# A change to a kernel

A Trainium2 kernel in raw Bass. Each change is traced through the code before it is run; then its result is given, and at the end why.

## The inputs

From the reference program:

~~~python
kernel_name = 'mk_gps_d1_gnn_r8_762b44'
~~~

The reference program's inputs, by name, type and shape:

~~~text
x: float32 [6250, 256]
src: int32 [100000]
dst: int32 [100000]
L0_gnn_fc1_w: float32 [256, 256]
L0_gnn_attn_l1: float32 [8, 32]
L0_gnn_attn_r1: float32 [8, 32]
L0_gnn_bias1: float32 [256]
L0_gnn_fc2_w: float32 [256, 256]
L0_gnn_attn_l2: float32 [1, 256]
L0_gnn_attn_r2: float32 [1, 256]
L0_gnn_bias2: float32 [256]
L0_gnn_wb0: float32 [256, 256]
L0_gnn_bb0: float32 [256]
L0_gnn_wb1: float32 [256, 512]
L0_gnn_bb1: float32 [256]
L0_mix_w_qkv: float32 [256, 768]
L0_mix_b_qkv: float32 [768]
L0_mix_norm_g: float32 [256]
L0_mix_norm_b: float32 [256]
L0_mix_w_fc1: float32 [256, 768]
L0_mix_b_fc1: float32 [768]
L0_mix_w_fc2: float32 [768, 256]
L0_mix_b_fc2: float32 [256]
L0_ffn_gate_w: float32 [256, 8]
L0_ffn_gate_b: float32 [8]
L0_ffn_w1: float32 [8, 256, 1024]
L0_ffn_b1: float32 [8, 1024]
L0_ffn_w2: float32 [8, 1024, 256]
L0_ffn_b2: float32 [8, 256]
~~~

## The kernel

This version passes the check below. Parts that the changes do not touch are left out, as marked.

~~~python
from contextlib import ExitStack
import concourse.bass as bass
from concourse import mybir
F32 = mybir.dt.float32
I32 = mybir.dt.int32
U32 = mybir.dt.uint32
BF16 = mybir.dt.bfloat16
ALU = mybir.AluOpType
ACT = mybir.ActivationFunctionType
AX = mybir.AxisListType.X
P = 128
N, D = 6250, 256
NODES_T = 125
NT = N // NODES_T
E = 100000
ET = -(-E // P)
ROWS = 112
RT = 7
ET_PAD = ROWS * RT
# ... lines 20 to 25 stand in the diff
WIN = P + 2
ROW_E = P + WIN
H1, D1 = 8, 32
BIG = 1e30
PAD_DST = 1000000
EPS = 1e-5
HIDDEN = 3 * D
EXPERTS, FF = 8, 1024
CAP = -(-5 * N // (4 * EXPERTS))
SLOTS = 1000
XROWS = EXPERTS * SLOTS + N
assert NODES_T * NT == N and ET + NT - 1 <= BATCHES * GROUP and ET < ET_PAD and CAP <= SLOTS and BATCHES % 2 == 0
class Memory:
    pass
class Chain:
    def __init__(self, eng, sem, turn=0, per_turn=0, base=0):
        self.eng, self.sem, self.turn, self.per_turn, self.base, self.n = eng, sem, turn, per_turn, base, 0
    def done(self, ins):
        ins.then_inc(self.sem, 1)
        self.n += 1
        return self.n
    def wait(self, n=None):
        n = self.n if n is None else n
        self.eng.wait_ge(self.sem, self.turn * self.per_turn + (self.base + n))
    def wait_apart(self, hold):
        self.wait()
        self.eng.sem_inc(hold, 1)
    def close(self):
        assert self.n == self.per_turn, (self.n, self.per_turn)
        return self.base + self.n
# ... lines 56 to 59 left out
def over_pairs(eng, body, ring=2):
    pairs = NT // 2
    assert NT % 2 == 0 and pairs % ring == 1
    with eng.Fori(0, pairs // ring) as i:
        for u in range(ring):
            body(i * ring + u, u, i, True)
    body(pairs - 1, 0, pairs // ring, False)
def place(u, i, ring, n, ahead=0):
    return (u + ahead) % n, i * (ring // n) + (u + ahead) // n
def of_pair(dram, p):
    return dram[bass.ds(p * 2 * NODES_T, 2 * NODES_T), :].rearrange("(k p) d -> p k d", p=NODES_T)
def build_steps(nc, m):
    with ExitStack() as scope:
        ei = sb(nc, scope, "ei", [ROWS, RT, ROW_E], I32)
# ... lines 74 to 76 left out
        last = sb(nc, scope, "last", [ROWS, RT])
# ... lines 78 to 83 left out
        edge_i = sb(nc, scope, "edge_i", [P, RT], I32)
        node_t = sb(nc, scope, "node_t", [P, RT])
        node_i = sb(nc, scope, "node_i", [P, RT], I32)
        base = sb(nc, scope, "base", [P, RT])
        rows = sb(nc, scope, "rows", [P, RT, ROW_E])
# ... lines 89 to 102 left out
        gathered = m.sem("rows_of_steps_gathered")
# ... lines 104 to 112 left out
        with nc.Block() as block:
            @block.gpsimd
            def _(pool):
# ... lines 116 to 121 left out
                pool.affine_select(out=m.ident[:, :], in_=m.ident[:, :], compare_op=ALU.not_equal, fill=1.0,
# ... lines 123 to 135 left out
                for c in range(RT):
                    pool.indirect_dma_start(
                        out=rows[:, c, :], out_offset=None, in_=m.edge_tab[:, :],
                        in_offset=bass.IndirectOffsetOnAxis(ap=edge_i[:, c:c + 1].bitcast(U32), axis=0),
                    ).then_inc(gathered, 16)
            @block.sync
            def _(sp):
                nonlocal n_loads
                sp.wait_ge(padded, 3)
                for t in range(RT):
                    full = rows_of(t)
                    first = t * ROWS
                    sp.dma_start(ei[0:full, t, 0:P],
                                 bass.AP(tensor=m.src.tensor, offset=first * P, ap=[[P, full], [1, P]])
                                 ).then_inc(loaded, 16)
                    lo = 1 if t == 0 else 0
                    sp.dma_start(ei[lo:full, t, P:ROW_E],
                                 bass.AP(tensor=m.dst.tensor, offset=(first + lo) * P - 1,
                                         ap=[[P, full - lo], [1, WIN]])).then_inc(loaded, 16)
# ... lines 155 to 178 left out
                sp.dma_start(m.node_tab[:, :], m.step_node[0:STEPS].rearrange("(a b) -> a b", a=1)).then_inc(stored, 16)
                sp.dma_start(m.cont_dl[:, :], bass.AP(tensor=m.step_cont.tensor, offset=0,
                                                      ap=[[0, H1], [GROUP, BATCHES + 2]])).then_inc(stored, 16)
# ... lines 182 to 189 left out
            def _(dve):
                me = Chain(dve, own)
# ... lines 192 to 215 left out
                dve.wait_ge(gathered, 16 * RT)
                for c in range(RT):
                    me.done(dve.tensor_scalar(dl[:, c, :], rows[:, c, P + 1:ROW_E - 1], base[:, c:c + 1], -1.0,
                                              ALU.subtract, ALU.max))
                me.done(dve.tensor_tensor(flag[:, :, :], rows[:, :, P + 1:ROW_E], rows[:, :, P:ROW_E - 1], ALU.not_equal))
# ... lines 221 to 245 left out
            def _(pe):
                pe.wait_ge(consts, 8)
                pe.wait_ge(gathered, 16 * RT)
                pe.wait_ge(flags_made, 1)
                for q in range(2 * RT):
# ... lines 251 to 254 left out
                    pe.transpose(tp[q % 4][:, 0:w], (rows[0:w, c, 0:P], dl[0:w, c, :])[q % 2],
                                 m.ident[0:w, 0:w]).then_inc(turned, 1)
def fold_weights(nc, m):
    with ExitStack() as scope:
# ... lines 259 to 272 left out
        folded = m.sem("weights_folded")
# ... lines 274 to 285 left out
        with nc.Block() as block:
            @block.sync
            def _(sp):
                nonlocal loads
                def load(to, frm):
                    nonlocal loads
                    sp.dma_start(to, frm).then_inc(loaded, 16)
                    loads += 1
                for k, name in enumerate(["L0_gnn_fc1_w", "L0_gnn_wb0", "L0_gnn_fc2_w"]):
                    load(raw[:, :, k * D:k * D + D], m.io[name].rearrange("(r p) c -> p r c", p=P))
                load(raw[:, :, 3 * D:5 * D], m.io["L0_gnn_wb1"].rearrange("(r p) c -> p r c", p=P))
                load(wqkv[:, :, :], m.io["L0_mix_w_qkv"].rearrange("(r p) c -> p r c", p=P))
                for k, name in enumerate(["L0_gnn_attn_l1", "L0_gnn_attn_r1", "L0_gnn_attn_l2", "L0_gnn_attn_r2"]):
                    load(att[:, :, k], m.io[name].rearrange("h d -> (h d)").rearrange("(r p) -> p r", p=P))
                for k, name in enumerate(["L0_gnn_bias1", "L0_gnn_bias2", "L0_ffn_gate_b"]):
                    w = EXPERTS if k == 2 else D
                    to = m.gate_bb[:, :] if k == 2 else m.bias_b[:, k, :]
                    load(to, m.io[name].rearrange("(a b) -> a b", a=1).to_broadcast([P, w]))
                for k, name in enumerate(["L0_gnn_bb0", "L0_gnn_bb1", "L0_mix_b_fc2"]):
                    load(m.brow[:, k, :], m.io[name].rearrange("(a b) -> a b", a=1))
                load(m.brow[:, 3:6, :], m.io["L0_mix_b_qkv"].rearrange("(a k b) -> a k b", a=1, k=3))
                load(m.gate_w[:, :, :], m.io["L0_ffn_gate_w"].rearrange("(r p) c -> p r c", p=P))
# ... lines 308 to 315 left out
            def _(pe):
# ... lines 317 to 321 left out
                pe.wait_ge(folded, 1)
# ... lines 323 to 327 left out
                ins.then_inc(folded, 1)
            @block.vector
            def _(dve):
                me = Chain(dve, own)
# ... lines 332 to 344 left out
                dve.sem_inc(folded, 1)
# ... lines 346 to 348 left out
                dve.wait_ge(folded, 2)
# ... lines 350 to 354 left out
def project_nodes(nc, m):
    with ExitStack() as scope:
# ... lines 357 to 382 left out
        with nc.Block() as block:
            @block.sync
            def _(sp):
                def load(i):
                    for u in range(2):
                        t = i * 2 + u
                        sp.wait_ge(x_used, t + 1)
                        sp.dma_start(xt[:, u, :], m.x[bass.ds(t * NODES_T, NODES_T), :]).then_inc(x_in[u], 16)
# ... lines 391 to 397 left out
                load(0)
                with nc.sync.Fori(0, NT // 2 - 1) as i:
                    load(i + 1)
# ... lines 401 to 406 left out
            def _(pool):
# ... lines 408 to 410 left out
                with nc.gpsimd.Fori(0, NT) as t:
# ... lines 412 to 414 left out
            def _(dve):
# ... lines 416 to 421 left out
                with nc.vector.Fori(0, NT // 2) as i:
                    me = Chain(dve, own, i, 8)
                    for u in range(2):
# ... lines 425 to 427 left out
                        me.wait_apart(m.hold)
# ... lines 429 to 442 left out
            def _(pe):
# ... lines 444 to 469 left out
                with nc.tensor.Fori(0, NT // 2 - 1) as i:
# ... lines 471 to 477 left out
            def _(act):
                def take_turned(t, u, fill):
                    act.wait_ge(xT_done, t + 1)
                    act.wait_ge(xn_sent[u], 32 * fill + 32)
# ... lines 482 to 497 left out
                with nc.scalar.Fori(0, NT // 2 - 1) as i:
# ... lines 499 to 510 left out
def mixer_attention(nc, m):
    with ExitStack() as scope:
# ... lines 513 to 532 left out
        with nc.Block() as block:
# ... lines 534 to 580 left out
            def _(dve):
                me = Chain(dve, own)
# ... lines 583 to 630 left out
def mixer(nc, m):
    W = 2 * NODES_T
    with ExitStack() as scope:
# ... lines 634 to 650 left out
        used = m.sem("mix_in_used")
# ... lines 652 to 665 left out
        with nc.Block() as block:
            @block.sync
            def _(sp):
                def load(p, u):
                    at = bass.ds(p * W, W)
                    sp.wait_ge(used, p + 1)
                    sp.dma_start(xn[:, u], m.xn_d[at, :].rearrange("(k p) d -> p k d", p=NODES_T)).then_inc(inn[u], 16)
                    sp.dma_start(xT[:, u], m.xT_d[bass.ds(p * 2 * P, 2 * P), :].rearrange("(k p) d -> p k d", p=P)
                                 ).then_inc(inn[u], 16)
                def turn(p, u, i, more):
                    if more:
                        load(p + 1, 1 - u)
                load(0, 0)
# ... lines 679 to 688 left out
            def _(dve):
                dve.sem_inc(used, 2)
                for u in range(2):
                    dve.sem_inc(sent[u], 16)
                def normalise(me, p, u):
# ... lines 694 to 697 left out
                    dve.sem_inc(used, 1)
# ... lines 699 to 702 left out
                    me.wait_apart(m.hold)
# ... lines 704 to 713 left out
                def turn(p, u, i, more):
                    me = Chain(dve, own, p, 10 if more else 2, start.n if more else start.n + 8 * (pairs - 1))
# ... lines 716 to 727 left out
                start = Chain(dve, own)
# ... lines 729 to 735 left out
            def _(pe):
                def attend(u, fill):
                    pe.wait_ge(inn[u], 32 * fill + 32)
# ... lines 739 to 792 left out
                    act.dma_start(of_pair(m.mix_d, p), o[:, u]).then_inc(sent[u], 16)
                take_turned(0)
                over_pairs(nc.scalar, turn)
def convolve(nc, m, name, heads, width, table, er, acc, degree):
    H, C = heads, width + 1
    W = H * C + (1 if degree else 0)
    ROW = H * C + H
    R = GROUP * H
    folded = H == 1
# ... lines 802 to 809 stand in the diff
        hot = t("hot", [P, GROUP, NODES_T])
        parts = t("parts", [NODES_T, NT, 3, H], BF16)
        rest = t("rest", [NODES_T, 2, NT, H])
        er_s = t("er_s", [NODES_T, 2, GROUP, 3, H], BF16)
        z = t("z", [P, GROUP, H])
        under = t("under", [P, GROUP, H])
        lz = t("lz", [P, GROUP, H])
        fw = t("fw", [R, P])
        top = t("top", [R, P])
        bw = t("bw", [R, P])
        of_row = t("of_row", [R, GROUP])
        of_head = t("of_head", [R, H])
        ends = t("ends", [R, GROUP, 2])
        run = t("run", [H, 2 * GROUP])
        met = t("met", [H, 2, 2 * GROUP + 2])
        spread = t("spread", [H, 2, GROUP, H])
        fall = t("fall", [H, 1])
        ln_scale = t("ln_scale", [H, NODES_T])
        scale = t("scale", [NODES_T, H])
        ex = t("ex", [P, GROUP, H]) if folded else ps(nc, scope, f"{name}_pX", [P, GROUP, H])
        wr = t("wr", [P, 2, CHUNK, W]) if not folded else None
        pE = ps(nc, scope, f"{name}_pE")
        pT = ps(nc, scope, f"{name}_pT")
        pS = ps(nc, scope, f"{name}_pS")
        pA = [ps(nc, scope, f"{name}_pA{k}") for k in range(4)]
        pB = pT[:, P:P + R]
        pL, pI = pT[0:H, 2 * P:2 * P + 2 * GROUP], pT[0:R, 2 * P + 64:2 * P + 66]
# ... lines 837 to 843 stand in the diff
        ends_ready, ends_met, spread_ready, starts_done = s("ends_ready"), s("ends_met"), s("spread_ready"), s("starts_done")
        sel_ready, sel_done, scale_ready = s("sel_ready"), s("sel_done"), s("scale_ready")
        t_ready, ex_ready, wr_ready = s("t_ready"), s("ex_ready"), s("wr_ready")
# ... lines 847 to 860 stand in the diff
                def load_dl(n, u):
                    sp.dma_start(dl_b[:, u, :],
                                 m.step_dl[bass.ds(n * GROUP, GROUP), :].rearrange("(a s) e -> a (s e)", a=1)
                                 .to_broadcast([NODES_T, GE])).then_inc(loaded[u], 16)
                def load_flags(n, u):
                    frm = m.step_flag[bass.ds(n * GROUP, GROUP), 0:H, :].rearrange("s h e -> (s h) e") if H == H1 else \
                        m.step_flag[bass.ds(n * GROUP, GROUP), 0, :]
                    sp.dma_start(flags[:, u, :], frm).then_inc(flags_in[u], 16)
                for n in range(2):
# ... lines 870 to 880 left out
                with nc.sync.Fori(0, BATCHES // 2 - 2) as i:
                    for u in range(2):
                        b = i * 2 + u
                        sp.wait_ge(hotT_ready, b + 3)
                        load_dl(b + 4, u)
                        sp.wait_ge(scans_done, b + 2)
                        load_flags(b + 3, 1 - u)
                sp.wait_ge(scans_done, LAST - 1)
                load_flags(LAST, LAST % 2)
                if degree:
                    sp.wait_ge(zeroed, 16)
            @block.gpsimd
# ... lines 893 to 899 stand in the diff
                                pool.wait_ge(agg_done, free * GROUP + (q + 1) * CHUNK)
                            else:
                                pool.wait_ge(wr_ready, free * QS + (q + 1))
                            pool.sem_inc(m.hold, 1)
                        if q == 0:
                            pool.wait_ge(idx_ready, n + 1)
                            pool.sem_inc(m.hold, 1)
# ... lines 907 to 927 stand in the diff
                        act.copy(er_s[:, par, k:k + 1].rearrange("p a c h -> p a (c h)"),
                                 parts[:, bass.ds(j, 1)].rearrange("p a c h -> p a (c h)")).then_inc(er_ready, 1)
                def one_hot_nodes(me, par, fill):
                    act.wait_ge(loaded[par], fill * 16 + 16)
                    me.done(act.activation(dl_b[:, par, :], dl_b[:, par, :], ACT.Abs, bias=m.lane[0:NODES_T, :],
                                           scale=-1.0))
                    me.wait()
                    act.activation(hotT[:, :], dl_b[:, par, :], ACT.Relu, bias=m.ones[0:NODES_T, 0:1], scale=-1.0
                                   ).then_inc(hotT_ready, 1)
                def one_hot_edges(me, n, q):
                    if folded:
                        return
                    part = hot[:, q * CHUNK:(q + 1) * CHUNK, :]
                    for k in range(q * CHUNK, (q + 1) * CHUNK):
                        me.done(act.activation(hot[:, k, :], m.iota[:, :], ACT.Abs,
                                               bias=m.dl_all[:, bass.ds(n * GROUP + k, 1)], scale=-1.0))
                    me.wait()
                    act.activation(part, part, ACT.Relu, bias=m.ones[:, 0:1], scale=-1.0).then_inc(hot_ready, 1)
                def exps(n):
                    act.wait_ge(sel_done, n + 1)
                    act.activation(scale[:, :], pS[0:NODES_T, 0:H], ACT.Exp).then_inc(scale_ready, 1)
                    act.wait_ge(t_ready, n + 1)
# ... lines 950 to 990 stand in the diff
                    dve.scalar_tensor_tensor(lz[:, :, :], z[:, :, :], 0.2, z[:, :, :], ALU.mult, ALU.max).then_inc(lz_ready, 1)
                def row_forward(me, n, par, fill):
                    dve.wait_ge(flags_in[par], fill * 16 + 16)
                    dve.wait_ge(lzT_done, n + 1)
                    me.forward = me.done(dve.tensor_tensor_scan(fw[:, :], flags[:, par, 0:P], pT[0:R, 0:P], -BIG,
                                                                ALU.add, ALU.max))
                def row_backward(me, par):
                    me.wait(me.forward)
                    me.back = me.done(dve.tensor_tensor_scan(top[:, ::-1], flags[:, par, P:0:-1], fw[:, ::-1], -BIG,
# ... lines 1000 to 1005 left out
                def link_forward(me, n, par):
                    dve.wait_ge(ends_met, n + 1)
                    me.linked = me.done(dve.tensor_tensor_scan(run[:, :], m.link_tab[0:H, bass.ds(n * (2 * GROUP), 2 * GROUP)],
                                                               pL, met[:, par, 0:1], ALU.add, ALU.max))
                def link_backward(me, n, par):
                    me.wait(me.linked)
                    me.met = me.done(dve.tensor_tensor_scan(
                        met[:, par, 2 * GROUP:0:-1],
                        m.link_back[0:H, bass.ds(n * (2 * GROUP), 2 * GROUP)], run[:, ::-1], -BIG, ALU.add, ALU.max))
                def spread_ends(me, par):
                    me.wait(me.met)
                    got = met[:, par, :]
                    for d in range(2):
                        ins = dve.tensor_tensor(
                            spread[:, d], m.ident[0:H, 0:H].rearrange("a (k h) -> a k h", k=1).to_broadcast([H, GROUP, H]),
                            got[:, 3 * d:3 * d + 2 * GROUP - 1:2].rearrange("a (k h) -> a k h", h=1).to_broadcast([H, GROUP, H]),
                            ALU.mult)
                        ins.then_inc(spread_ready, 1)
                def carry_over(me, par):
                    me.fell = me.done(dve.tensor_tensor(fall[:, :], met[:, par, 0:1], met[:, par, 1:2], ALU.subtract))
                    me.done(dve.tensor_copy(met[:, 1 - par, 0:1], run[:, 2 * GROUP - 1:2 * GROUP]))
                def carry_scale(me, n):
                    me.wait(me.fell)
                    dve.tensor_scalar(ln_scale[:, :], m.iota[0:H, :], m.cont_dl[0:H, bass.ds(n, 1)], fall[:, 0:1],
                                      ALU.is_equal, ALU.mult).then_inc(sel_ready, 1)
                def whole_forward(me, n, par):
                    dve.wait_ge(starts_done, n + 1)
                    me.whole = me.done(dve.tensor_tensor_scan(fw[:, :], flags[:, par, 0:P], top[:, :], pI[:, 0:1],
                                                              ALU.add, ALU.max))
                def whole_backward(me, par):
                    me.wait(me.whole)
                    dve.tensor_tensor_scan(bw[:, ::-1], flags[:, par, P:0:-1], fw[:, ::-1], pI[:, 1:2], ALU.add, ALU.max
                                           ).then_inc(scans_done, 1)
                def shifted(n):
# ... lines 1040 to 1046 stand in the diff
                    if folded:
                        for k in range(k0, k0 + CHUNK):
                            ins = dve.tensor_scalar(hot[:, k, :], m.iota[:, :], m.dl_all[:, bass.ds(b * GROUP + k, 1)],
                                                    ex[:, k, :], ALU.is_equal, ALU.mult)
# ... lines 1051 to 1057 stand in the diff
                dve.sem_inc(add_done, 4)
                start.done(dve.memset(acc[:, :, :], 0.0))
                start.done(dve.memset(met[:, :, :], -BIG))
                if degree:
                    start.done(dve.memset(wr[:, :, :, W - 1:W], 1.0))
                alike = m.ident[0:R, 0:R]
                start.done(dve.tensor_reduce(of_row[:, :], alike.rearrange("r (k h) -> r k h", k=GROUP), AX, ALU.add))
                start.done(dve.tensor_reduce(of_head[:, :], alike.rearrange("r (k h) -> r h k", k=GROUP), AX, ALU.add))
                left = er[:, :, :]
# ... lines 1067 to 1074 left out
                logit_sums(start, 0, 0, 0)
                edge_logits(start)
                row_forward(start, 0, 0, 0)
                row_backward(start, 0)
                row_ends(start)
                link_forward(start, 0, 0)
                link_backward(start, 0, 0)
                spread_ends(start, 0)
                carry_over(start, 0)
                whole_forward(start, 0, 0)
                whole_backward(start, 0)
# ... lines 1086 to 1098 stand in the diff
                            if k == 0:
                                me.wait(scaled)
                            else:
                                dve.wait_ge(add_done, b * GROUP + (k + 4))
                            dve.wait_ge(agg_done, b * GROUP + (k + 1))
# ... lines 1104 to 1117 stand in the diff
                    if more:
                        row_forward(me, n, par, fill)
                    add(2)
# ... lines 1121 to 1127 stand in the diff
                    if more:
                        link_forward(me, n, par)
                    add(6)
# ... lines 1131 to 1137 stand in the diff
                    add(8)
                    if more:
                        carry_scale(me, n)
                    add(9)
                    if more:
                        whole_forward(me, n, par)
# ... lines 1144 to 1155 stand in the diff
                    pe.wait_ge(hotT_ready, n + 1)
                    pe.wait_ge(er_ready, n * GROUP + GROUP)
                    for k in range(GROUP):
                        for c in range(3):
                            ins = pe.matmul(pE[:, k * H:(k + 1) * H], hotT[:, k * P:(k + 1) * P], er_s[:, par, k, c, :],
                                            start=(c == 0), stop=(c == 2))
                    ins.then_inc(er_done, 1)
                def turn_logits(n):
                    pe.wait_ge(lz_ready, n + 1)
                    pe.transpose(pT[0:R, 0:P], lz[:, :, :].rearrange("p k h -> p (k h)"), m.ident[:, :]).then_inc(lzT_done, 1)
                def meet_ends(n):
                    pe.wait_ge(ends_ready, n + 1)
                    pe.sem_inc(m.hold, 1)
                    pe.matmul(pL, of_head[:, :], ends[:, :, :].rearrange("r k s -> r (k s)"), start=True, stop=True
                              ).then_inc(ends_met, 1)
                def start_rows(n):
                    pe.wait_ge(spread_ready, 2 * n + 2)
                    pe.sem_inc(m.hold, 1)
                    for d in range(2):
                        ins = pe.matmul(pI[:, d:d + 1], spread[:, d].rearrange("a k h -> a (k h)"), m.ones[0:H, 0:1],
                                        start=True, stop=True)
                    ins.then_inc(starts_done, 1)
                def turn_max(n):
                    pe.wait_ge(scans_done, n + 1)
                    pe.sem_inc(m.hold, 1)
                    pe.transpose(pB, bw[:, :], m.ident[0:R, 0:R]).then_inc(c_back, 1)
                def turn_scale(n):
                    pe.wait_ge(sel_ready, n + 1)
                    pe.sem_inc(m.hold, 1)
                    pe.matmul(pS[0:NODES_T, 0:H], ln_scale[:, :], m.ident[0:H, 0:H], start=True, stop=True
                              ).then_inc(sel_done, 1)
                def sum_step(b, u, k):
                    q = k // CHUNK
                    if k % CHUNK == 0:
                        if not folded:
                            pe.wait_ge(hot_ready, b * QS + (q + 1))
# ... lines 1192 to 1198 stand in the diff
                meet_ends(0)
                start_rows(0)
                turn_max(0)
                turn_scale(0)
                spread_er(1, 1)
                def turn(b, u, i, more, again):
                    for k in range(GROUP):
                        sum_step(b, u, k)
                        if more and k == 1:
# ... lines 1208 to 1221 stand in the diff
        z = sb(nc, scope, "z", [NODES_T, 4, 2, 2, D])
        inv = sb(nc, scope, "inv", [NODES_T, NT, H1])
        h = sb(nc, scope, "h", [NODES_T, 2, 2, D])
        hT = sb(nc, scope, "hT", [P, 2, 2, W])
        stage = sb(nc, scope, "stage2", [NODES_T, 2, 2, ROW2])
        z1n = sb(nc, scope, "z1n", [NODES_T, 2, 2, D])
        pT = [ps(nc, scope, f"qT{k}") for k in range(2)]
        pA = [[ps(nc, scope, f"qA{k}{j}") for j in range(2)] for k in range(2)]
        pZ = [ps(nc, scope, f"qZ{k}") for k in range(2)]
        inn = [m.sem(f"skip_in{u}") for u in range(4)]
        used, h_ready, hT_done, hT_ready = m.sem("skip_used"), m.sem("h1_ready"), m.sem("h1T_done"), m.sem("h1T_ready")
# ... lines 1233 to 1235 left out
        own, own_act, ones_in = m.sem("finish_first_dve"), m.sem("finish_first_act"), m.sem("second_ones")
        flat = lambda a: a.rearrange("p k d -> p (k d)")
        with nc.Block() as block:
            @block.sync
            def _(sp):
                def load(p, u, i, more):
                    sp.wait_ge(used, p + 1)
                    sp.dma_start(z[:, u].rearrange("p k j d -> p k (j d)"), of_pair(m.z_d, p)).then_inc(inn[u], 16)
                over_pairs(nc.sync, load, 4)
# ... lines 1245 to 1252 left out
            def _(dve):
                start = Chain(dve, own)
                dve.sem_inc(used, 4)
# ... lines 1256 to 1267 left out
                def finish(me, p, q, fill, v):
                    dve.wait_ge(inn[q], 16 * fill + 16)
# ... lines 1270 to 1280 left out
                def turn(p, u, i, more):
                    me = Chain(dve, own, p, 5 if more else 1, start.n if more else start.n + 4 * (NT // 2 - 1))
                    if more:
                        finish(me, p + 1, *place(u, i, 4, 4, 1), (u + 1) % 2)
                    v, fill = place(u, i, 4, 2)
                    dve.wait_ge(proj_done, p + 1)
                    dve.wait_ge(z1_sent[v], fill * 16 + 16)
# ... lines 1288 to 1290 left out
                    dve.sem_inc(used, 1)
# ... lines 1292 to 1321 left out
            def _(act):
# ... lines 1323 to 1326 left out
                def turn(p, u, i, more):
                    me = Chain(act, own_act, p, 6)
                    v, fill = place(u, i, 4, 2)
# ... lines 1330 to 1332 left out
                    act.wait_ge(sent[v], fill * 16 + 16)
# ... lines 1334 to 1347 left out
def route(nc, m):
    W = 2 * NODES_T
    with ExitStack() as scope:
# ... lines 1351 to 1353 left out
        ring = sb(nc, scope, "scatter_ring", [NODES_T, 2, 5, D])
# ... lines 1355 to 1366 left out
        before = sb(nc, scope, "before", [NODES_T, NT, EXPERTS])
# ... lines 1368 to 1371 left out
        slot = sb(nc, scope, "slot", [NODES_T, NT])
        slot_i = sb(nc, scope, "slot_i", [NODES_T, NT], I32)
# ... lines 1374 to 1379 left out
        used, var_ready, rstd_ready, xn_ready = s("route_used"), s("route_var"), s("route_rstd"), s("route_xn")
        xT_done, xT_ready, gate_done, own = s("route_xT_done"), s("route_xT_ready"), s("gate_done"), s("route_dve")
        own_act, xn_used = s("route_act"), s("route_xn_used")
        made = s("route_consts")
        hot_ready, counted, exp_done = s("hot2_ready"), s("counted"), s("gate_exp")
        slots_ready, slot_moved, scattered = s("slots_ready"), s("slot_moved"), s("rows_scattered")
        ring_used, ring_ready = s("scatter_ring_used"), s("scatter_ring_ready")
        with nc.Block() as block:
            @block.sync
            def _(sp):
                def load(p, u, i, more):
                    sp.wait_ge(used, p + 1)
                    for k, frm in enumerate((m.x, m.mix_d, m.z1_d2)):
                        sp.dma_start(tin[:, u, k], of_pair(frm, p)).then_inc(inn[u], 16)
                over_pairs(nc.sync, load, 4)
            @block.gpsimd
            def _(pool):
# ... lines 1397 to 1408 left out
                pool.affine_select(out=tri[:, :], in_=tri[:, :], compare_op=ALU.is_ge, fill=0.0, base=0,
                                   pattern=[[1, NODES_T]], channel_multiplier=-1).then_inc(made, 1)
            @block.vector
            def _(dve):
                start = Chain(dve, own)
                dve.sem_inc(used, 4)
# ... lines 1415 to 1419 left out
                def add_up(me, p, q, fill, v):
                    dve.wait_ge(inn[q], 48 * fill + 48)
# ... lines 1422 to 1433 left out
                    dve.sem_inc(used, 1)
                    for k in range(2):
                        me.done(dve.bn_stats(stats[:, k, :], m.acc[:, bass.ds(p * 2 + k, 1), 0:D].rearrange("p a d -> p (a d)")))
                    me.wait_apart(m.hold)
# ... lines 1438 to 1449 left out
                def turn(p, u, i, more):
                    me = Chain(dve, own, p, 12 if more else 2, start.n if more else start.n + 10 * (NT // 2 - 1))
# ... lines 1452 to 1475 left out
            def _(act):
                def turn(p, u, i, more):
                    me = Chain(act, own_act, p, 2)
# ... lines 1479 to 1490 left out
        with nc.Block() as block:
            @block.vector
            def _(dve):
                me = Chain(dve, m.sem("places_dve"))
# ... lines 1495 to 1538 left out
                me.done(dve.scalar_tensor_tensor(slot[:, :], first[:, :], float(SLOTS), pos[:, :], ALU.mult, ALU.add))
                me.wait()
                me.done(dve.tensor_copy(m.read_at[:, :], slot[:, :]))
                me.done(dve.tensor_tensor(slot[:, :], slot[:, :], spare[:, :], ALU.subtract))
                me.wait()
                me.done(dve.tensor_tensor(slot[:, :], slot[:, :], kept[:, :], ALU.mult))
                me.wait()
                me.done(dve.tensor_tensor(slot[:, :], slot[:, :], spare[:, :], ALU.add))
                me.wait()
                dve.tensor_copy(slot_i[:, :], slot[:, :]).then_inc(slots_ready, 1)
# ... lines 1549 to 1556 left out
            def _(act):
                act.wait_ge(hot_ready, 1)
                act.activation(logit[:, :, :], logit[:, :, :], ACT.Exp).then_inc(exp_done, 1)
                with nc.scalar.Fori(0, NT // 10) as i:
                    act.wait_ge(ring_used, i + 1)
                    for u in range(2):
                        act.copy(ring[:, u], xn_all[:, bass.ds(i * 10 + u * 5, 5), :]).then_inc(ring_ready, 1)
            @block.gpsimd
            def _(pool):
                pool.sem_inc(ring_used, 1)
                pool.wait_ge(slots_ready, 1)
                with nc.gpsimd.Fori(0, NT // 10) as i:
                    pool.tensor_copy(m.slot10[:, :], slot_i[:, bass.ds(i * 10, 10)]).then_inc(slot_moved, 1)
                    pool.wait_ge(slot_moved, i + 1)
                    for k in range(10):
                        if k % 5 == 0:
                            pool.wait_ge(ring_ready, i * 2 + (k // 5 + 1))
                            pool.sem_inc(m.hold, 1)
                        pool.indirect_dma_start(
                            out=m.xbuf[:, :], out_offset=bass.IndirectOffsetOnAxis(ap=m.slot10[:, k:k + 1].bitcast(U32), axis=0),
                            in_=ring[:, k // 5, k % 5, :], in_offset=None).then_inc(scattered, 16)
                    pool.wait_ge(scattered, 160 * i + 160)
                    pool.sem_inc(ring_used, 1)
def experts(nc, m):
    HT = 4
    W = HT * NODES_T
    FQ = FF // P
    with ExitStack() as scope:
# ... lines 1585 to 1603 left out
        def turns(eng, body):
            with eng.Fori(0, EXPERTS // 2) as i:
                for v in range(2):
                    for u in range(2):
                        body(i * 4 + (v * 2 + u), v, u, i, i * 2 + v)
        with nc.Block() as block:
            @block.sync
            def _(sp):
# ... lines 1612 to 1620 left out
                turns(nc.sync, turn)
# ... lines 1622 to 1624 left out
            def _(pe):
# ... lines 1626 to 1653 left out
                turns(nc.tensor, turn)
            @block.scalar
            def _(act):
# ... lines 1657 to 1668 left out
                turns(nc.scalar, turn)
# ... lines 1670 to 1672 left out
            def _(dve):
# ... lines 1674 to 1688 left out
                turns(nc.vector, turn)
def combine(nc, m, out):
    K = 5
    with ExitStack() as scope:
        at = sb(nc, scope, "read_now", [NODES_T, 2, K], I32)
        yr = sb(nc, scope, "yr", [NODES_T, 2, K, D])
        mask = sb(nc, scope, "maskc", [NODES_T, K, D], U32)
# ... lines 1696 to 1698 left out
        moved, scaled, done, own, zero_made = s("read_moved"), s("y_scaled"), s("combined"), s("combine_dve"), s("zero_made")
        y_in = [s(f"y_in{u}") for u in range(2)]
        sent = [s(f"out_sent{u}") for u in range(2)]
        def turns(eng, body):
            with eng.Fori(0, NT // K // 2) as i:
                for u in range(2):
                    body(i * 2 + u, u, i)
        with nc.Block() as block:
            @block.gpsimd
            def _(pool):
                pool.memset(zero[:, :, :], 0.0).then_inc(zero_made, 1)
                def turn(n, u, i):
                    pool.wait_ge(sent[u], 16 * i + 16)
                    pool.sem_inc(m.hold, 1)
                    pool.tensor_copy(at[:, u, :], m.read_at[:, bass.ds(n * K, K)]).then_inc(moved, 1)
                    pool.wait_ge(moved, n + 1)
                    pool.sem_inc(m.hold, 1)
                    for k in range(K):
                        pool.indirect_dma_start(out=yr[:, u, k, :], out_offset=None, in_=m.ybuf[:, :],
                                                in_offset=bass.IndirectOffsetOnAxis(ap=at[:, u, k:k + 1].bitcast(U32), axis=0)
                                                ).then_inc(y_in[u], 16)
                turns(nc.gpsimd, turn)
            @block.scalar
            def _(act):
# ... lines 1723 to 1727 left out
                turns(nc.scalar, turn)
            @block.sync
            def _(sp):
# ... lines 1731 to 1734 left out
                turns(nc.sync, turn)
# ... lines 1736 to 1738 left out
            def _(dve):
# ... lines 1740 to 1742 left out
                def turn(n, u, i):
                    me = Chain(dve, own, n, 5)
# ... lines 1745 to 1747 left out
                    me.wait_apart(m.hold)
# ... lines 1749 to 1752 left out
                    me.wait_apart(m.hold)
# ... lines 1754 to 1757 left out
                turns(nc.vector, turn)
C1, C2 = D1 + 1, D + 1
ROW1, ROW2 = H1 * C1 + H1, C2 + 1
def gps_layer(nc, io, out):
    with ExitStack() as ctx:
# ... lines 1763 to 1784 left out
        m.step_node = dram("step_node", [RT * P], I32)
# ... lines 1786 to 1796 left out
        m.idx_all, m.dl_all = t("idx_all", [P, STEPS], I32), t("dl_all", [P, STEPS])
        m.link_tab, m.link_back = t("link_tab", [H1, 2 * STEPS + 1]), t("link_back", [H1, 2 * STEPS])
        m.node_tab, m.cont_dl = t("node_tab", [1, STEPS], I32), t("cont_dl", [H1, BATCHES + 2])
# ... lines 1800 to 1805 left out
        m.prob, m.read_at, m.slot10 = t("prob", [NODES_T, NT]), t("read_at", [NODES_T, NT], I32), t("slot10", [NODES_T, 10], I32)
        once = lambda name: ctx.enter_context(nc.semaphore(name))
        m.hold = once("hold")
# ... lines 1809 to 1850 left out
~~~

## The check

Each version is built for the chip and then run in the instruction-level simulator with its race detector on. The run must end, and the outputs must be finite and agree with the reference within bounds. A version can fail by a data race, a semaphore race, a deadlock, NaN or inf, wrong values, a read of memory that it has not written, or a refusal by the build. The simulator fills memory that was never written with NaN and refuses most reads of bytes that still belong to an earlier tile.

## Change 1, to the kernel above

~~~diff
--- before.py
+++ after.py
@@ -20,6 +20,7 @@
 GROUP = 16
 BATCHES = 52
 CHUNK = 4
+RING = 3
 QS = GROUP // CHUNK
 STEPS = (BATCHES + 2) * GROUP
 GE = GROUP * P
@@ -802,8 +803,8 @@
     with ExitStack() as scope:
         def t(n, shape, dt=F32):
             return sb(nc, scope, f"{name}_{n}", shape, dt)
-        idx = t("idx", [P, 4, GROUP], I32)
-        rows = t("rows", [P, 2, GROUP, ROW])
+        idx = t("idx", [P, RING, GROUP], I32)
+        rows = t("rows", [P, RING, GROUP, ROW])
         dl_b = t("dl_b", [NODES_T, 2, GE], BF16)
         flags = t("flags", [R, 2, P + 1])
         hotT = t("hotT", [NODES_T, GE], BF16)
@@ -837,7 +838,7 @@
         s = lambda n: m.sem(f"{name}_{n}")
         loaded = [s(f"dl_in{u}") for u in range(2)]
         flags_in = [s(f"flags_in{u}") for u in range(2)]
-        gathered = [s(f"rows_in{u}") for u in range(2)]
+        gathered = [s(f"rows_in{u}") for u in range(RING)]
         idx_ready, scans_done = s("idx_ready"), s("scans_done")
         hotT_ready, er_ready, er_done = s("hotT_ready"), s("er_ready"), s("er_done")
         lz_ready, lzT_done, c_back = s("lz_ready"), s("lzT_done"), s("c_back")
@@ -847,14 +848,15 @@
         agg_done, add_done, own, parts_ready = s("agg_done"), s("add_done"), s("own"), s("parts_ready")
         hot_ready, own_act, zeroed = s("hot_ready"), s("own_act"), s("expert_rows_zeroed")
         LAST = BATCHES - 1
-        def turns(eng, body):
-            with eng.Fori(0, BATCHES // 2 - 1) as i:
-                for u in range(2):
-                    body(i * 2 + u, u, i, True, True)
-            body(LAST - 1, 0, BATCHES // 2 - 1, True, False)
-            body(LAST, 1, BATCHES // 2 - 1, False, False)
-        def after(u, i, ahead):
-            return (u + ahead) % 2, i + (u + ahead) // 2
+        def turns(eng, body, ring):
+            full = (LAST - 1) // ring * ring
+            with eng.Fori(0, full // ring) as i:
+                for u in range(ring):
+                    body(i * ring + u, u, i, True, True)
+            for b in range(full, BATCHES):
+                body(b, b - full, full // ring, b < LAST, b < LAST - 1)
+        def after(u, i, ahead, ring, n):
+            return (u + ahead) % n, i * (ring // n) + (u + ahead) // n
         with nc.Block() as block:
             @block.sync
             def _(sp):
@@ -893,7 +895,7 @@
             def _(pool):
                 def index(n, v):
                     pool.tensor_copy(idx[:, v, :], m.idx_all[:, bass.ds(n * GROUP, GROUP)]).then_inc(idx_ready, 1)
-                def gather(n, u, v, free, more):
+                def gather(n, u, free, more):
                     for q in range(QS):
                         if free is not None:
                             if folded:
@@ -907,21 +909,21 @@
                         for k in range(q * CHUNK, (q + 1) * CHUNK):
                             pool.indirect_dma_start(
                                 out=rows[:, u, k, :], out_offset=None, in_=table[:, :],
-                                in_offset=bass.IndirectOffsetOnAxis(ap=idx[:, v, k:k + 1].bitcast(U32), axis=0),
+                                in_offset=bass.IndirectOffsetOnAxis(ap=idx[:, u, k:k + 1].bitcast(U32), axis=0),
                             ).then_inc(gathered[u], 16)
                         if q == 0 and more:
-                            index(n + 1, (v + 1) % 4)
+                            index(n + 1, (u + 1) % RING)
                 index(0, 0)
-                gather(0, 0, 0, None, True)
-                gather(1, 1, 1, None, True)
-                with nc.gpsimd.Fori(0, BATCHES // 4 - 1) as i:
-                    for u in range(4):
-                        gather(i * 4 + (u + 2), u % 2, (u + 2) % 4, i * 4 + u, True)
-                for n in (LAST - 1, LAST):
-                    gather(n, n % 2, n % 4, n - 2, n < LAST)
+                for n in range(RING):
+                    gather(n, n, None, True)
+                with nc.gpsimd.Fori(0, (LAST - RING) // RING) as i:
+                    for u in range(RING):
+                        gather(i * RING + (u + RING), u, i * RING + u, True)
+                for n in range(LAST - (LAST - RING) % RING, BATCHES):
+                    gather(n, n % RING, n - RING, n < LAST)
             @block.scalar
             def _(act):
-                regs = [act.alloc_register(f"{name}_act{k}") for k in range(2 * GROUP)]
+                regs = [act.alloc_register(f"{name}_act{k}") for k in range(GROUP)]
                 def take_er(par, lot):
                     for k in range(GROUP):
                         j = act.snap(lot[k], min_val=0, max_val=NT - 1)
@@ -950,41 +952,44 @@
                     act.activation(ex[:, :, :], under[:, :, :], ACT.Exp).then_inc(ex_ready, 1)
                 start = Chain(act, own_act)
                 act.wait_ge(parts_ready, 1)
-                act.load(regs, m.node_tab[0:1, 0:2 * GROUP])
+                act.load(regs, m.node_tab[0:1, 0:GROUP])
                 one_hot_nodes(start, 0, 0)
-                take_er(0, regs[0:GROUP])
+                take_er(0, regs)
+                act.load(regs, m.node_tab[0:1, GROUP:2 * GROUP])
                 for q in range(QS):
                     one_hot_edges(start, 0, q)
                 act.wait_ge(er_done, 1)
                 one_hot_nodes(start, 1, 0)
-                take_er(1, regs[GROUP:2 * GROUP])
+                take_er(1, regs)
+                act.load(regs, m.node_tab[0:1, 2 * GROUP:3 * GROUP])
                 exps(0)
+                per_turn = (0 if folded else GROUP) + 1
                 def turn(b, u, i, more, again):
-                    me = Chain(act, own_act, b, (0 if folded else GROUP) + 1, start.n)
                     if again:
-                        if u == 0:
-                            act.load(regs, m.node_tab[0:1, bass.ds(i * (2 * GROUP) + 2 * GROUP, 2 * GROUP)])
-                        take_er(u, regs[u * GROUP:(u + 1) * GROUP])
+                        me = Chain(act, own_act, b, per_turn, start.n)
+                        take_er(u % 2, regs)
                         act.wait_ge(er_done, b + 2)
-                        one_hot_nodes(me, *after(u, i, 2))
-                    elif more:
-                        me = Chain(act, own_act, 0, 0 if folded else GROUP, start.n + (LAST - 1) * ((0 if folded else GROUP) + 1))
+                        one_hot_nodes(me, *after(u, i, 2, 2, 2))
+                    else:
+                        me = Chain(act, own_act, 0, per_turn - 1, start.n + (LAST - 1) * per_turn)
                     if more:
                         for q in range(QS):
                             if not folded:
                                 act.wait_ge(agg_done, b * GROUP + (q + 1) * CHUNK)
                             one_hot_edges(me, b + 1, q)
                             if q == 1:
+                                if again:
+                                    act.load(regs, m.node_tab[0:1, bass.ds(b * GROUP + 3 * GROUP, GROUP)])
                                 exps(b + 1)
                         me.close()
-                turns(nc.scalar, turn)
+                turns(nc.scalar, turn, 2)
             @block.vector
             def _(dve):
                 regs = [dve.alloc_register(f"{name}_dve{k}") for k in range(2 * GROUP)]
-                def logit_sums(me, n, par, fill):
+                def logit_sums(me, n, slot, fill):
                     dve.wait_ge(er_done, n + 1)
-                    dve.wait_ge(gathered[par], fill * (16 * GROUP) + 16 * GROUP)
-                    me.summed = me.done(dve.tensor_tensor(z[:, :, :], rows[:, par, :, H * C:ROW],
+                    dve.wait_ge(gathered[slot], fill * (16 * GROUP) + 16 * GROUP)
+                    me.summed = me.done(dve.tensor_tensor(z[:, :, :], rows[:, slot, :, H * C:ROW],
                                                           pE[:, 0:R].rearrange("p (k h) -> p k h", k=GROUP), ALU.add))
                 def edge_logits(me):
                     me.wait(me.summed)
@@ -1040,7 +1045,7 @@
                     dve.wait_ge(c_back, n + 1)
                     dve.tensor_tensor(under[:, :, :], lz[:, :, :],
                                       pB.rearrange("p (k h) -> p k h", k=GROUP), ALU.subtract).then_inc(t_ready, 1)
-                def weighted(b, u, q):
+                def weighted(b, slot, q):
                     k0 = q * CHUNK
                     if q == 0:
                         dve.wait_ge(ex_ready, b + 1)
@@ -1051,7 +1056,7 @@
                         ins.then_inc(wr_ready, 1)
                     else:
                         dve.tensor_tensor(wr[:, q % 2, :, 0:H * C].rearrange("p k (h c) -> p k h c", h=H),
-                                          rows[:, u, k0:k0 + CHUNK, 0:H * C].rearrange("p k (h c) -> p k h c", h=H),
+                                          rows[:, slot, k0:k0 + CHUNK, 0:H * C].rearrange("p k (h c) -> p k h c", h=H),
                                           ex[:, k0:k0 + CHUNK, :].rearrange("p k (h a) -> p k h a", a=1)
                                           .to_broadcast([P, CHUNK, H, C]), ALU.mult).then_inc(wr_ready, 1)
                 start = Chain(dve, own)
@@ -1086,13 +1091,15 @@
                 carry_scale(start, 0)
                 shifted(0)
                 start.wait()
+                weighted(0, 0, 0)
+                dve.load(regs[0:GROUP], m.node_tab[0:1, 0:GROUP])
                 def turn(b, u, i, more, again):
                     me = Chain(dve, own, b, 9 if more else 1, start.n if more else start.n + LAST * 8)
-                    if u == 0:
-                        dve.load(regs, m.node_tab[0:1, bass.ds(i * (2 * GROUP), 2 * GROUP)])
-                    nodes = [dve.snap(r, min_val=0, max_val=NT - 1) for r in regs[u * GROUP:(u + 1) * GROUP]]
-                    n, par = b + 1, (u + 1) % 2
-                    fill = i + (u + 1) // 2
+                    now, then = [regs[k * GROUP:(k + 1) * GROUP] for k in (u % 2, (u + 1) % 2)]
+                    nodes = [dve.snap(r, min_val=0, max_val=NT - 1) for r in now]
+                    n, slot, par = b + 1, u % RING, (u + 1) % 2
+                    next_slot, rows_fill = after(u, i, 1, 6, RING)
+                    fill = after(u, i, 1, 6, 2)[1]
                     def add(*ks):
                         for k in ks:
                             part = acc[:, bass.ds(nodes[k], 1), 0:W]
@@ -1104,14 +1111,13 @@
                             dve.tensor_tensor(part, part, pA[k % 4][0:NODES_T, 0:W].rearrange("p (a c) -> p a c", a=1),
                                               ALU.add).then_inc(add_done, 1)
                     part = acc[:, bass.ds(nodes[0], 1), 0:H * C].rearrange("p a (h c) -> p (a h) c", h=H)
-                    weighted(b, u, 0)
                     dve.wait_ge(add_done, b * GROUP + 4)
                     dve.wait_ge(scale_ready, b + 1)
                     scaled = me.done(dve.tensor_tensor(part, part, scale[:, :].rearrange("p (h a) -> p h a", a=1)
                                                        .to_broadcast([NODES_T, H, C]), ALU.mult))
                     if more:
-                        logit_sums(me, n, par, fill)
-                    weighted(b, u, 1)
+                        logit_sums(me, n, next_slot, rows_fill)
+                    weighted(b, slot, 1)
                     if more:
                         edge_logits(me)
                     add(0, 1)
@@ -1121,7 +1127,7 @@
                     if more:
                         row_backward(me, par)
                     add(3)
-                    weighted(b, u, 2)
+                    weighted(b, slot, 2)
                     if more:
                         row_ends(me)
                     add(4, 5)
@@ -1131,7 +1137,7 @@
                     if more:
                         link_backward(me, n, par)
                     add(7)
-                    weighted(b, u, 3)
+                    weighted(b, slot, 3)
                     if more:
                         spread_ends(me, par)
                         carry_over(me, par)
@@ -1144,12 +1150,16 @@
                     add(10)
                     if more:
                         whole_backward(me, par)
-                    add(11, 12)
+                        dve.load(then, m.node_tab[0:1, bass.ds(n * GROUP, GROUP)])
+                    add(11)
                     if more:
                         shifted(n)
-                    add(13, 14, 15)
+                    add(12, 13)
+                    if more:
+                        weighted(n, next_slot, 0)
+                    add(14, 15)
                     me.close()
-                turns(nc.vector, turn)
+                turns(nc.vector, turn, 6)
             @block.tensor
             def _(pe):
                 def spread_er(n, par):
@@ -1192,7 +1202,7 @@
                         pe.wait_ge(wr_ready, b * QS + (q + 1))
                     pe.wait_ge(add_done, b * GROUP + (k + 1))
                     pe.matmul(pA[k % 4][0:NODES_T, 0:W], hot[:, k, :],
-                              rows[:, u, k, 0:C] if folded else wr[:, q % 2, k % CHUNK, :], start=True, stop=True
+                              rows[:, u % RING, k, 0:C] if folded else wr[:, q % 2, k % CHUNK, :], start=True, stop=True
                               ).then_inc(agg_done, 1)
                 spread_er(0, 0)
                 turn_logits(0)
@@ -1208,14 +1218,14 @@
                             turn_logits(b + 1)
                         if more and k == 5:
                             meet_ends(b + 1)
-                        if more and k == 8:
+                        if more and k == 9:
                             start_rows(b + 1)
                             turn_scale(b + 1)
                         if more and k == 11:
                             turn_max(b + 1)
-                        if again and k == 13:
-                            spread_er(b + 2, u)
-                turns(nc.tensor, turn)
+                        if again and k == 15:
+                            spread_er(b + 2, u % 2)
+                turns(nc.tensor, turn, 6)
 def finish_first(nc, m):
     W = 2 * NODES_T
     with ExitStack() as scope:
~~~

### Trace

1. Hunks in order.
- `RING = 3` is new.
- In `convolve`, `idx` goes from 4 to 3 slots, `rows` from 2 to 3, and `gathered` from 2 to 3 semaphores.
- `turns` takes a `ring`; `after` takes `ring, n`.
- `gather` uses one slot number `u` for both `rows` and `idx`. Three batches are primed without a free wait, and the loop frees batch n-3.
- ScalarE keeps 16 registers and loads them one batch at a time.
- VectorE takes slot and fill from `after`, moves `weighted(·,·,0)` to the end of the previous turn, and loads `then` registers mid-turn.
- TensorE moves `start_rows`/`turn_scale` from k 8 to 9 and `spread_er` from 13 to 15, and reads `rows[:, u % RING, ...]`.

2. Loop cover. With ring 2, `full` = 50//2*2 = 50: 25 trips, then b = 50 and 51. With ring 6, `full` = 48: 8 trips, then b = 48..51 with u = 0..3, i = 8. `more` is false only at 51, `again` false at 50 and 51. The pool loop has (51-3)//3 = 16 trips, n = 3..50; the tail starts at 51 - 48%3 = 51, giving `gather(51, 0, 48, False)`. All 52 batches appear once.

3. Slots and fills on VectorE. `after(u, i, 1, 6, 3)` at i=0, u=0 gives slot 1, fill 0 (batch 1). At i=4, u=5: slot 0, fill 8+2 = 10 (batch 30, 30//3 = 10). At b=50: u=2, i=8 gives slot 0, fill 17 (51//3 = 17). The `flags` fill `after(u,i,1,6,2)[1]` at b=50 is 24+1 = 25, which is 51//2. Counts match `dve.wait_ge(gathered[slot], fill * (16 * GROUP) + 16 * GROUP)`.

4. Is a `rows` chunk refilled while it is read? Gather n, chunk q waits `wr_ready` >= (n-3)*4+q+1, or for folded `agg_done` >= (n-3)*16+(q+1)*4. The first names the VectorE read of that chunk, the second the matmuls. The logit columns were read by `logit_sums(n-3)`, whose completion `me.wait(me.summed)` holds before any `weighted` of that batch. Chunk reuse is ordered.

5. Is `wr` overwritten early by the moved `weighted(n, next_slot, 0)`? It writes `wr[:, 0]`, last read by k = 8..11 of batch b. `add(11)` has waited `agg_done` >= b*16+12, so those matmuls ended. In the folded case it writes `hot` 0..3, whose matmuls ended at add 3. `ex` is guarded by `dve.wait_ge(ex_ready, b + 1)` with the new batch number. The first call, `weighted(0, 0, 0)`, follows `start.wait()`.

6. Can the moved call deadlock? In turn b VectorE needs `ex_ready` b+2 before add 14. ScalarE's `exps(b+1)` needs `sel_done` b+2 (PE at k=9, after `carry_scale` behind add 8) and `t_ready` b+2 (`shifted`, before add 12). Its edge parts need `agg_done` b*16+8. `add(9)` comes before `whole_forward` and needs matmul 9, which `sum_step(9)` issues before PE enters the k==9 block. `turn_max` at k=11 needs `whole_backward` after add 10, and matmul 10 is issued. `shifted` needs `c_back`, after matmul 11. `spread_er` at k=15 needs ScalarE's one-hot for b+2, held only by `er_done` b+2 from the previous turn. No cycle is visible.

7. PSUM. `pT` is shared by logits, `pL`, `pI` and `pB`. `start_rows` follows `spread_ready`, so the `pL` read is over; `turn_max` follows `scans_done`; `turn_logits(b+1)` follows `lz_ready`, issued on VectorE behind `shifted(b)`. `spread_er(b+2)` rewrites `pE` after `turn_logits(b+1)` waited for `lz_ready`, so `logit_sums(b+1)` has read it. No same-bank pair is left open.

8. Registers and chains. ScalarE loads batch b+3 in turn b after `take_er` of b+2; the last start is 49*16+48 = 832, ending at 848 of 864. VectorE snaps `now`, loads the other half, and six trips keep parity. The ScalarE tail base is start.n + 50*per_turn with per_turn-1 steps, which closes. The number of live snapped values is a builder matter not shown. `rows` grows 17408 bytes per partition; the whole total cannot be formed.

9. Is an `idx` slot rewritten while gathers still use it? `index(n + 1, (u + 1) % RING)` is issued after the four chunk-0 gathers of batch n and writes slot (n+1)%3 = (n-2)%3, which holds the indices of batch n-2. Batch n waited only for batch n-3. Priming trip: `index(0,0)`; gather 0 issues 4 DMAs, `index(1,1)`, 12 more; gather 1 issues 4, `index(2,2)`, 12 more; gather 2 issues 4, then `index(3, 0)` overwrites `idx[:, 0, :]`. All three have `free` = None. The only waits passed are `idx_ready` >= 1, 2, 3, which concern pool copies, not DMA completion. The sixteen gathers of batch 0 read `idx[:, 0, k:k+1]`, and nothing has waited on `gathered[0]`.

10. Middle trip, n = 20: chunk 0 waits `wr_ready` >= 17*4+1, the weighting of batch 17, placed at the end of turn 16. Then `index(21, 0)` writes the slot of batch 18. VectorE first waits for batch 18's gathers in `logit_sums` of turn 17, which is later. In the first convolution the gap repeats every trip.

11. Before the change, gather n waited on batch n-2, and four slots meant `index(n+1)` touched n-3, whose gathers were already consumed. The free distance grew by one while the index ring shrank by one.

12. Does issue order on the pool queue close it? The Trainium skill's DMA page gives the completion semaphore as the order a kernel author has, and its GPSIMD page says a later Pool instruction may start on one core while others still work on the earlier one. Descriptors are built by a pair of Q7 cores while the copy runs on all eight, so queue position is no order for these bytes. Whether the detector attributes the offset read to issue time is not printed.

13. Weighing: everything else traced closes. The rewrite of `idx` slot 0 by `index(3, 0)` against batch 0's gathers is unordered on the first trip of the first convolution. Values may still come out right by timing, so the race detector is expected to report it first. Remaining doubt is the treatment of the offset read as finished at issue.

Verdict before the run: it fails with a data race (chance of passing: 35 in 100).

### Result

The version failed with a data race.

~~~text
RaceCondition: Single-core race (core 0)
WRITE(conv1_idx) without proper synchronization with prior op READ(conv1_idx) that updates conv1_rows_in0 to 16, but this WRITE only waited on conv1_rows_in0 >= 0 since its last clear or decrement (88 increments before that are not counted).
Prior Instruction I-1623 :  PL DMACopy out=[dt.float32@conv1_rows_set:[[13056, 128], [1, 272]]] in=[dt.float32@tab1_set:[[272, 6250], [1, 272]], dt.uint32@conv1_idx_set:[[48, 128], [1, 1]], R[Pool_last_index_1621]] queue=qPoolDynamic mode=Copy oob_is_err=True cce_op=AluOpType.bypass single_packet=False ant_dge_precooked=False  update:S[conv1_rows_in0]+=16
Current Instruction I-1735 :  PL TensorCopy out=[dt.int32@conv1_idx_set:[[48, 128], [1, 16]]] in=[dt.int32@idx_all_set+48:[[864, 128], [1, 16]]]  update:S[conv1_idx_ready]++1
~~~

## Trying a fix

Step 9 found it: I-1735 reads `idx_all_set+48` and writes `conv1_idx_set` slot 0, so it is `index(3, 0)`; I-1623 is batch 0's first gather, completion 16 on `conv1_rows_in0`. Reuse must trail the n-3 wait; six index slots supply that and divide evenly by three row slots.

~~~diff
--- before.py
+++ after.py
@@ -804,5 +804,5 @@
         def t(n, shape, dt=F32):
             return sb(nc, scope, f"{name}_{n}", shape, dt)
-        idx = t("idx", [P, RING, GROUP], I32)
+        idx = t("idx", [P, 2 * RING, GROUP], I32)
         rows = t("rows", [P, RING, GROUP, ROW])
         dl_b = t("dl_b", [NODES_T, 2, GE], BF16)
@@ -896,5 +896,5 @@
                 def index(n, v):
                     pool.tensor_copy(idx[:, v, :], m.idx_all[:, bass.ds(n * GROUP, GROUP)]).then_inc(idx_ready, 1)
-                def gather(n, u, free, more):
+                def gather(n, u, v, free, more):
                     for q in range(QS):
                         if free is not None:
@@ -910,16 +910,16 @@
                             pool.indirect_dma_start(
                                 out=rows[:, u, k, :], out_offset=None, in_=table[:, :],
-                                in_offset=bass.IndirectOffsetOnAxis(ap=idx[:, u, k:k + 1].bitcast(U32), axis=0),
+                                in_offset=bass.IndirectOffsetOnAxis(ap=idx[:, v, k:k + 1].bitcast(U32), axis=0),
                             ).then_inc(gathered[u], 16)
                         if q == 0 and more:
-                            index(n + 1, (u + 1) % RING)
+                            index(n + 1, (v + 1) % (2 * RING))
                 index(0, 0)
                 for n in range(RING):
-                    gather(n, n, None, True)
-                with nc.gpsimd.Fori(0, (LAST - RING) // RING) as i:
-                    for u in range(RING):
-                        gather(i * RING + (u + RING), u, i * RING + u, True)
-                for n in range(LAST - (LAST - RING) % RING, BATCHES):
-                    gather(n, n % RING, n - RING, n < LAST)
+                    gather(n, n, n, None, True)
+                with nc.gpsimd.Fori(0, (LAST - RING) // (2 * RING)) as i:
+                    for u in range(2 * RING):
+                        gather(i * (2 * RING) + (u + RING), u % RING, (u + RING) % (2 * RING), i * (2 * RING) + u, True)
+                for n in range(LAST - (LAST - RING) % (2 * RING), BATCHES):
+                    gather(n, n % RING, n % (2 * RING), n - RING, n < LAST)
             @block.scalar
             def _(act):
~~~

`index(n + 1)` now overwrites batch n-5, while gather n has already waited for batch n-3, so all its offset reads have ended; priming overwrites nothing. Eight trips cover n = 3..50 and the tail covers 51. Row slots and free waits are unchanged. The index tile grows by 192 bytes per partition and the pool body doubles, which could meet a space or register limit. A fault hidden behind the first race remains the larger risk. Chance of passing: 82 in 100.

The patched version passed the check.

The run confirms that `conv1_idx` no longer races; the patched version was not run on a chip. It cures the fault with no added wait, giving up 192 bytes per partition of `idx` and a shorter pool body. "Reuse must trail the n-3 wait" is too strong: a wait on batch n-2's own `gathered` semaphore would also order the write. Four index slots would reach batch n-3; six let the unrolled slot numbers repeat.

## Why change 1 failed

The rule comes from the message: for the checker, a DMA's read of its offsets ends at its completion increment. The kernel before the change had four `idx` slots, so `index(n + 1)` hit batch n-3, already consumed when `free` named n-2.

Harm on a chip is unclear: `idx_ready` >= 3 puts every core past `index(2, 2)`, queued behind batch 0's gathers, so their descriptors were probably built.

The trace in hindsight. Steps 9 and 10 decided it: the first names the pair that the message reports, the second shows the same gap in a middle trip of the first convolution.

One step is false. Step 6 says the one-hot for b+2 is "held only by `er_done` b+2", but `one_hot_nodes` also waits `act.wait_ge(loaded[par], fill * 16 + 16)`. The conclusion of no cycle stands. Step 8's "six trips" is a slip of wording: a trip has six turns and there are eight trips, as step 2 counts; the parity does hold, since six is even.

Step 12 left open whether the offset read ends at issue; the result settles that the checker holds it to the completion increment. It also overlooked that `idx_ready` >= 3 bears on the chip.

Step 8's doubts about space and live snapped values are settled, since the version built and ran. The patched version passed with the rest of the change in place, so no second fault lay behind the race for this check.

To carry over. When a ring of gather indices is shortened, or the wait that its reuse relies on is moved to an earlier batch, name the batch whose slot each prefetch copy overwrites and find a wait that follows the completion of that batch's own gathers, the unguarded priming trips included.
